# A change to a kernel

A Trainium2 kernel in raw Bass. Each change is traced through the code before it is run; then its result is given, and at the end why.

## The inputs

From the reference program:

~~~python
kernel_name = 'mk_recurrent_d2_jaxref_r8_cf61c7'
~~~

The reference program's inputs, by name, type and shape:

~~~text
L0_attn_x: float32 [1, 1024, 512]
L0_attn_Wqk_w: float32 [128, 512]
L0_attn_Wqk_b: float32 [128]
L0_attn_Wv_w: float32 [64, 512]
L0_attn_Wv_b: float32 [64]
L0_attn_Wo_w: float32 [512, 64]
L0_attn_Wo_b: float32 [512]
L0_ffn_W_base: float32 [512, 512]
L0_ffn_b_base: float32 [512]
L0_ffn_W_router: float32 [8, 512]
L0_ffn_A: float32 [8, 16, 512]
L0_ffn_B: float32 [8, 512, 16]
L1_attn_Wq: float32 [4096, 512]
L1_attn_Wk: float32 [1024, 512]
L1_attn_Wv: float32 [1024, 512]
L1_attn_Wo: float32 [512, 4096]
L1_attn_q_norm_w: float32 [128]
L1_attn_k_norm_w: float32 [128]
L1_ffn_w_up_codes: int32 [704512]
L1_ffn_w_up_absmax: float32 [11008]
L1_ffn_b_up: float32 [1376]
L1_ffn_w_up_lora_a: float32 [512, 16]
L1_ffn_w_up_lora_b: float32 [16, 1376]
L1_ffn_w_down_codes: int32 [704512]
L1_ffn_w_down_absmax: float32 [11008]
L1_ffn_b_down: float32 [512]
L1_ffn_w_down_lora_a: float32 [1376, 16]
L1_ffn_w_down_lora_b: float32 [16, 512]
~~~

## The kernel

This version passes the check below. Parts that the changes do not touch are left out, as marked.

~~~python
import math
import numpy as np
import concourse.bass as bass
from concourse import mybir
from contextlib import ExitStack
F32 = mybir.dt.float32
F32R = mybir.dt.float32r
I32 = mybir.dt.int32
ALU = mybir.AluOpType
ACT = mybir.ActivationFunctionType
AX = mybir.AxisListType
P = 128
TOK, D = 1024, 512
NT, KT = TOK // P, D // P
H0, E0 = 8, 8
NEXP, RANK0 = 8, 16
HKV, GRP, HD = 8, 4, 128
FF, RANK1 = 1376, 16
FT = -(-FF // P)
# ... lines 20 to 28 left out
UNITS, HEADS = 4, 4
NBX = UNITS * NT
W_H, W_L = 0, 5120
WOUT = KT * 768
QT = 10240
KTR = 12288
VN = 14336
PT = 16384
# ... lines 37 to 48 left out
C_BUP = C_QKW + 2
C_SLOPE = C_BUP + FT
C_ISL = C_SLOPE + HKV * GRP
C_EXP = C_ISL + HKV * 5
NCONST = C_EXP + 9
# ... lines 54 to 72 left out
DELTA_AT = {0: (3,), 1: (4,), 2: (5,), 3: (6,), 4: (7,), 5: (8,), 6: (9, 10)}
QK_FIRST = ((0, 0), (2, 0), (2, 1))
QK_THEN = ((1, 0), (3, 0), (3, 1), (0, 1), (1, 1))
T_A = {}
for _x in ([("QK",) + x for x in QK_FIRST] + [("VAR", t) for t in range(NT)] + [("QK",) + x for x in QK_THEN]):
# ... lines 78 to 84 stand in the diff
    FILL += [("B", _t, 0), ("B", _t, 1), ("X", _t), ("B", _t, 2), ("B", _t, 3), ("HN", _t)]
FILL_X = 24
PAIRS = 16
PAIRS_PRE = 2
def pair(n):
# ... lines 90 to 93 left out
HIGH_AT = {22: ("K", 0, 0), 23: ("K", 0, 1), 26: ("Q", 0, 0), 27: ("Q", 0, 1), 29: ("Q", 0, 2), 30: ("Q", 0, 3)}
LOW_AT = {24: ("K", 0, 0), 25: ("K", 0, 1), 27: ("Q", 0, 0), 28: ("Q", 0, 1), 30: ("Q", 0, 2), 31: ("Q", 0, 3)}
def token_items(s, first, last):
    return [(kind, s - d) for d, kind in enumerate(("OS", "OH", "WO", "LS", "LA", "XT")) if first <= s - d < last]
def head_items(s):
    return token_items(s, 0, EARLY) if s >= 0 else []
def unit_items(x):
# ... lines 101 to 103 left out
    seq = [("ST", 0)] + maxima[0]
# ... lines 105 to 109 left out
M_AT = {("SH", 0): 0}
# ... lines 111 to 113 left out
        M_AT[_i] = _k
# ... lines 115 to 119 left out
STEPS = NT * HKV
# ... lines 121 to 123 left out
def block_of(n):
    return ORDER[n % NT]
def slot_items(n):
    j = n % NT
    nk = block_of(n) + 1
    s1, s2, kv = n + 1 < STEPS, n + 2 < STEPS, n + NT < STEPS
    seq = []
# ... lines 131 to 167 left out
    else:
# ... lines 169 to 186 left out
        put("WO")
# ... lines 188 to 191 left out
        weights("Q", 2, 3)
        keys(5, 6, 7)
    put("QK", when=s2)
    ffn(STEPS - 2, ("FH", 0))
    ffn(STEPS - 1, ("FH", 1), "UP")
    put("E", "DB")
    ffn(STEPS - 2, ("FL", 0))
# ... lines 199 to 223 stand in the diff
S_BASE = S_PRO + 4
W_BASE = len(W_AT)
PV_BASE = UNITS * NT
OT_BASE = 0
EX_PRO = 0
EX_BASE = EX_PRO + 4
C_PRO = {("K", 0, 0): 0, ("K", 0, 1): 1, ("Q", 0, 0): 2, ("Q", 0, 1): 3, ("Q", 0, 2): 4, ("Q", 0, 3): 5,
         ("K", 1, 0): 6, ("K", 1, 1): 7}
def _tables():
    t, s, w, pv = T_BASE, S_BASE, W_BASE, PV_BASE
    c = len(C_PRO)
    sq = 8
    at = {}
# ... lines 237 to 268 left out
AT, T_LAST, S_END, W_END, PV_END, NCHUNK = _tables()
# ... lines 270 to 278 left out
def at(g, i, name):
    if isinstance(g, int):
        return AT[LOOP * g + i, name]
    step = AT[LOOP + i, name] - AT[i, name] if i >= 0 else AT[2 * LOOP + i, name] - AT[LOOP + i, name]
    return g * step + AT[i, name]
# ... lines 284 to 289 left out
def hold(eng, sem, value, passed):
    eng.wait_ge(sem, value)
    if not isinstance(value, int):
        eng.sem_inc(passed, 1)
class Tally:
    def __init__(self, eng, sem, passed):
        self.eng, self.sem, self.passed, self.base, self.n = eng, sem, passed, 0, 0
    def done(self, ins):
        ins.then_inc(self.sem, 1)
        self.n += 1
    def settle(self):
        hold(self.eng, self.sem, self.base + self.n, self.passed)
    def link(self, ins):
        self.done(ins)
        self.settle()
# ... lines 305 to 307 left out
def program(nc, x, w0, w1, codes, absmax, lora, consts, rows, rel, out):
    with ExitStack() as ctx:
        def sb(name, shape, dt=F32):
            return ctx.enter_context(nc.sbuf_tensor(name, shape, dt))
        def sem(name):
            return ctx.enter_context(nc.semaphore(name))
        x1_dram = nc.dram_tensor("x1_scratch", (TOK, D), F32, kind="Internal").ap()
        wd_dram = nc.dram_tensor("dequantised", (P, FT * 1024), F32, kind="Internal").ap()
        XT = sb("XT", [P, 2, KT, TOK], F32R)
# ... lines 317 to 322 left out
        REL = sb("REL", [P, TOK])
        RAW = sb("RAW", [P, 2, RAWC])
        QN = sb("QN", [P, 5 * HD])
        VS = sb("VS", [P, 4, HD])
        DQ = sb("DQ", [P, 4, DQN])
        C = sb("C", [P, NCONST])
        JUNK = sb("JUNK", [P, 10, HD], mybir.dt.bfloat16)
        NM = sb("NM", [P, 8])
        SM = sb("SM", [P, 8])
        RI = sb("RI", [P, 8])
        SQ = sb("SQ", [P, 2, 5])
        SQB = sb("SQB", [P, 2, 5])
        SQC = sb("SQC", [P, 2, 5])
        INV = sb("INV", [P, 2, 5])
        SLC = sb("SLC", [P, 4])
        QKW = sb("QKW", [P, 2])
        ST = sb("ST", [P, 2, 6])
# ... lines 340 to 345 stand in the diff
        MS = sb("MS", [P, 5])
        BQ = sb("BQ", [P, 4])
        RS = sb("RS", [P, 2, 8])
        ON = sb("ON", [P, 2, P])
        LA = DQ[:, :, :].rearrange("p a n -> p (a n)")
        HN = LA[:, 0:1024]
        ROWS = LA[:, 1536:1536 + NROWS]
# ... lines 353 to 355 left out
        XS = [PBF[:, t * D:(t + 1) * D] for t in range(4)]
        XN = [PBF[:, (4 + t) * D:(5 + t) * D] for t in range(4)]
        TMP = [PBF[:, (8 + t) * D:(9 + t) * D] for t in range(4)]
        PT0 = [PBF[:, k * HEADS * D:(k + 1) * HEADS * D] for k in range(2)]
        VF = K2F[:, 0:2048].rearrange("p (b h e) -> p b h e", b=NT, h=H0)
        X1 = [REL[:, 0:D], REL[:, D:2 * D], QN[:, 0:D], VS[:, :, :].rearrange("p a n -> p (a n)")] + XS
        X1N = [TMP[2], TMP[3], TMP[2], TMP[3]] + XN
        KN = [QN[:, 4 * HD:5 * HD]] + [K2F[:, 3072 + k * P:3200 + k * P] for k in range(3)]
# ... lines 364 to 370 left out
        S = [ctx.enter_context(nc.psum_tensor(f"S{k}", [P, 1024], F32)) for k in range(2)]
        T = [ctx.enter_context(nc.psum_tensor(f"T{k}", [P, 512], F32)) for k in range(2)]
        VB = ctx.enter_context(nc.psum_tensor("VB", [P, 512], F32))
        WB = ctx.enter_context(nc.psum_tensor("WB", [P, 512], F32))
# ... lines 375 to 386 left out
        t_full = sem("t_full")
        t_act = sem("t_act")
        t_free = sem("t_free")
        m_full = sem("m_full")
        m_free = sem("m_free")
        s_full = sem("s_full")
        s_free = sem("s_free")
        w_full = sem("w_full")
        w_free = sem("w_free")
        pv_done = sem("pv_done")
# ... lines 397 to 408 left out
        st_exp = sem("st_exp")
        sums_ready = sem("sums_ready")
        on_ready = sem("on_ready")
        vf_clear = sem("vf_clear")
        exp_done = sem("exp_done")
        probs_ready = sem("probs_ready")
        w_high = sem("w_high")
        split = sem("split")
        v_split = sem("v_split")
        squares0 = sem("squares0")
        k0_inv = sem("k0_inv")
        k0_ready = sem("k0_ready")
        squares = sem("squares")
        inv_ready = sem("inv_ready")
        qk_ready = sem("qk_ready")
        var_ready = sem("var_ready")
        rstd_ready = sem("rstd_ready")
# ... lines 426 to 431 stand in the diff
        row_exp = sem("row_exp")
        y_ready = sem("y_ready")
        y_tanh = sem("y_tanh")
        gate_done = sem("gate_done")
# ... lines 436 to 459 left out
        def kv(group, off, n):
            return R[:, KTR + off:KTR + off + n] if group % 2 == 0 else K2[:, off:off + n]
        def kvf(group, off, n):
            return kv(group, off, n).bitcast(F32)
        def w1_view(kind, k, base):
            a, n = w1_place(kind, k)
            if kind != "K":
                return r(base + a, n)
            return r(base + k * 1536, 1536).rearrange("p (k n) -> p k n", k=2)[:, :, 512:768]
        def raw_view(kind, q):
            v = RAW[:, q % 2, 0:512]
            return v.rearrange("p (k n) -> p k n", k=2) if kind == "K" else v
        def y_psum(u):
            if u in (4, 5):
# ... lines 474 to 479 stand in the diff
            return tile((FW_HI, FW_LO)[half][j])[:, kt * P:(kt + 1) * P]
        def down_weights(half, j):
            return tile((FW_HI, FW_LO)[half][j])[:, 512:1024]
        def delta_bank(j, down):
            return VB if down and j >= 2 else WB
        def r(off, n, p=P):
            return R[0:p, off:off + n]
# ... lines 487 to 489 left out
        def _(sp):
            sp.dma_start(C[:, :], consts).then_inc(in_const, 16)
# ... lines 492 to 502 left out
            for t in range(4, NT):
                sp.wait_ge(xn_ready, t - 3)
# ... lines 505 to 637 left out
            row = (FT - 1) * 1024 + 512
# ... lines 639 to 654 left out
                sp.wait_ge(out_y[tt], 32)
        @block.gpsimd
        def _(pool):
            e = nc.gpsimd
            ch = Tally(pool, p_chain, p_passed)
# ... lines 660 to 670 stand in the diff
                ch.link(e.tensor_tensor(RI[:, k:k + 1], SM[:, k:k + 1], C[:, C_EXP + 5:C_EXP + 6], ALU.pow))
                e.tensor_scalar(pb(m, a, 0, L), pb(m, a, 0, L), RI[:, k:k + 1], scale,
                                ALU.mult, ALU.mult).then_inc(probs_ready, 1)
            def inverse_rms(g, m, count, n):
                k = m % 2
                hold(pool, squares, count, p_passed)
                ch.link(e.tensor_scalar(SQB[:, k, 0:n], SQ[:, k, 0:n], 1.0 / HD, RMS_EPS, ALU.mult, ALU.add))
                ch.link(e.tensor_tensor(SQC[:, k, 0:n], SQB[:, k, 0:n], C[:, C_EXP:C_EXP + n], ALU.pow))
                e.tensor_tensor(INV[:, k, 0:n], SQC[:, k, 0:n], C[:, bass.ds(g * 5 + C_ISL, n)], ALU.mult)\
                    .then_inc(inv_ready, 1)
            def inverse_k(b):
                hold(pool, squares0, b + 1, p_passed)
                ch.link(e.tensor_scalar(SQK[:, 1, b:b + 1], SQK[:, 0, b:b + 1], 1.0 / HD, RMS_EPS, ALU.mult, ALU.add))
                e.tensor_tensor(SQK[:, 2, b:b + 1], SQK[:, 1, b:b + 1], C[:, C_EXP:C_EXP + 1], ALU.pow)\
                    .then_inc(k0_inv, 1)
# ... lines 686 to 690 left out
            e.memset(C[FF % P:P, C_BUP + FT - 1:C_BUP + FT], 1.0).then_inc(pad_set, 1)
# ... lines 692 to 695 left out
            for q in range(W0_VAR):
                src, hi, lo, n = L0_CHUNKS[q]
                low_half(q, hi, lo, n)
                rstd(3 + q)
            for q in range(W0_VAR, NL0):
                src, hi, lo, n = L0_CHUNKS[q]
# ... lines 702 to 714 left out
            for t in range(NT):
                hn = HN[:, t * P:(t + 1) * P].rearrange("p (n r) -> p n r", r=RANK0)
                weight = RT[:, 7, t * NEXP:(t + 1) * NEXP].unsqueeze(2).to_broadcast([P, NEXP, RANK0])
                e.tensor_tensor(hn, hn, weight, ALU.mult).then_inc(hn_ready, 1)
            def shift0(u):
# ... lines 720 to 722 left out
                hi = r(PT, 16)
                ch.link(e.tensor_copy(hi, MX[:, :]))
                hi = hi.bitcast(F32).rearrange("p (b h) -> p b h", b=4)
# ... lines 726 to 728 left out
            def add_bias0(t):
                hold(pool, w_free, W_AT["F", t] + 1, p_passed)
                g = G[:, t * D:(t + 1) * D]
                e.tensor_tensor(g, g, ROWS[:, R_BB:R_BB + D], ALU.add).then_inc(y_ready, 1)
            def gate0(t):
# ... lines 734 to 736 left out
                e.tensor_tensor(g, g, TMP[t % 2], ALU.add).then_inc(gate_done, 1)
            def w1_low(kind, group, k):
# ... lines 739 to 741 left out
                e.tensor_tensor(w1_view(kind, k, W_L), raw_view(kind, q), w1_view(kind, k, W_H).bitcast(F32),
                                ALU.subtract).then_inc(split, 1)
            def add_x(t):
                hold(pool, w_free, W_AT["WO", t] + 1, p_passed)
                hold(pool, in_x[t % 4], 16 * (t // 4 + 3), p_passed)
                e.tensor_tensor(X1[t], X1[t], G[:, t * D:(t + 1) * D], ALU.add).then_inc(x1_ready, 1)
            pool.wait_ge(in_rows, 16)
            for x in range(NBX):
# ... lines 750 to 753 left out
                for it in unit_items(x):
                    if it[0] == "MM" and it[2] == PAIRS - 1:
                        shift0(it[1])
                    elif it[0] == "HN":
                        add_bias0(it[1])
                        if it[1]:
                            gate0(it[1] - 1)
                    elif it[0] == "WO":
# ... lines 762 to 777 stand in the diff
                divide(0, a, P, EX_PRO + a + 1, 1.0)
            def slot(g, i):
                n0 = g * LOOP + i
                known = LOOP * g + i if isinstance(g, int) else i
                L = block_of(i + 1) * P + P
                for it in slot_items(known):
                    if it == "V":
                        b, group = (i - 1) % NT, (i - 1) // NT + 1
                        hold(pool, t_act, at(g, i - 1, "PKV") + 1, p_passed)
                        hold(pool, pv_done, g * 72 + (PV_BASE + (i - 1) // NT * 36), p_passed)
# ... lines 788 to 815 left out
            def add_x1(u):
# ... lines 817 to 820 left out
                e.tensor_tensor(xx, xx, G[:, u * D:(u + 1) * D], ALU.add).then_inc(out_done, 1)
# ... lines 822 to 826 left out
        def _(act):
            e = nc.scalar
            act.wait_ge(in_const, 16)
            def high_xt(k, t):
                act.wait_ge(t_full, k + 1)
                e.activation(XT[:, 0, :, t * P:(t + 1) * P], T[k % 2][:, :].rearrange("p (k n) -> p k n", k=KT),
                             ACT.Copy).then_inc(t_act, 1)
# ... lines 834 to 840 left out
            def qk_halves(i, blk, bank):
                if i >= 2:
                    act.wait_ge(t_free, T_A[("QK",) + (QK_FIRST + QK_THEN)[i - 2]] + 1)
                e.activation(TMP[2 + i % 2], bank[:, :], ACT.Identity, bias=BQ[:, blk:blk + 1],
                             scale=MS[:, 2:3] if blk < 2 else MS[:, 4:5]).then_inc(qk_part, 1)
# ... lines 846 to 868 left out
            def exp0(x, p):
# ... lines 870 to 872 left out
                e.activation(PT0[x % 2][:, p * 1024:(p + 1) * 1024], S[p][:, :], ACT.Exp).then_inc(st_exp, 1)
            def high_hn(t):
                k = M_AT["X", t]
                act.wait_ge(m_full, k + 1)
                if t >= 2:
                    act.wait_ge(w_full, W_AT["F", t - 2] + 1)
                e.activation(r(OT + t % 2 * 256, P), T[k % 2][:, 0:P], ACT.Copy).then_inc(m_high, 1)
            def tanh0(t):
# ... lines 881 to 883 left out
                e.activation(TMP[t % 2], G[:, t * D:(t + 1) * D], ACT.Tanh, scale=0.5).then_inc(y_tanh, 1)
            def sums0(u):
                act.wait_ge(pv_done, (u + 1) * NT)
                if u == 3:
                    act.wait_ge(m_full, M_AT["X", NT - 1] + 1)
                e.activation(SUMS[u], VB[:, :], ACT.Copy).then_inc(sums_ready, 1)
            def w1_high(kind, group, k):
                q = QL1 + C_PRO[kind, group, k]
                act.wait_ge(in_raw[q % 2], 16 * (q // 2 + 1))
                e.activation(w1_view(kind, k, W_H), raw_view(kind, q), ACT.Copy).then_inc(w_high, 1)
            def high_on(t, k, full, high):
                act.wait_ge(full, k + 1)
                if t >= 2:
                    act.wait_ge(w_full, W_AT["WO", t - 2] + 1)
                e.activation(r(PT + 1024 + t % 2 * 256, P), T[k % 2][:, 0:P], ACT.Copy).then_inc(high, 1)
            for x in range(NBX):
                for it in unit_items(x):
# ... lines 901 to 904 left out
                    elif it[0] == "HN":
                        t = it[1]
                        act.wait_ge(w_full, W_AT["F", t] + 1)
                        e.activation(G[:, t * D:(t + 1) * D], WB[:, :], ACT.Copy).then_inc(w_free, 1)
                    elif it[0] == "B" and it[2] == 2:
                        tanh0(it[1] - 1)
                    elif it[0] == "OH":
                        high_on(it[1], M_AT[it], m_full, m_high)
                    elif it[0] == "XT":
                        k, t = M_AT[it], it[1]
                        act.wait_ge(m_full, k + 1)
                        e.activation(XT[:, 0, :, t * P:(t + 1) * P], T[k % 2][:, :].rearrange("p (k n) -> p k n", k=KT),
                                     ACT.Copy).then_inc(m_high, 1)
                if x in HIGH_AT:
                    w1_high(*HIGH_AT[x])
                if x and x % NT == 0:
                    sums0(x // NT - 1)
# ... lines 922 to 933 stand in the diff
                e.activation(VS[:, (m - 2) % 4, :], tk[:, HD:2 * HD], ACT.Copy).then_inc(t_act, 1)
            def high_q(m, tq, bq):
                act.wait_ge(t_full, tq)
                e.activation(r(QT + m % 2 * 1024, 512), bq[:, :], ACT.Copy, scale=QKW[:, 0:1]).then_inc(t_act, 1)
            def high_k(group, b, tk, bk):
                act.wait_ge(t_full, tk)
                e.activation(kv(group, b * P, P), bk[:, 0:P], ACT.Copy, scale=QKW[:, 1:2]).then_inc(t_act, 1)
            def exp1(m, a, L, count):
                act.wait_ge(s_free, count)
# ... lines 943 to 976 stand in the diff
                for ln in todo.get((jj, part), ()):
                    chunk = g * 4 + i // 4
                    to = {0: 1, 4: 2}.get(ln, 3)
                    if ln == 0:
                        act.wait_ge(in_codes, (chunk + 1) * 16)
                        act.wait_ge(out_dq, chunk * 16 + 16)
                    if ln > 1 and to == 3:
                        act.wait_ge(line_used, chunk * 6 + {2: 1, 3: 2, 5: 3, 6: 4, 7: 5}[ln])
                    if ln == 1:
                        act.wait_ge(dq_scaled, chunk + 1)
                    sc, bi = LINES[ln]
                    e.activation(DQ[:, to, :], CODES, ACT.Copy, scale=sc, bias=bi).then_inc(line, 1)
            def slot(g, i):
                known = LOOP * g + i if isinstance(g, int) else i
                n0 = g * LOOP + i
                L = block_of(i + 1) * P + P
                for it in slot_items(known):
                    if it[0] == "T":
                        kb = it[1]
                        c = at(g, i, ("PV", kb))
                        act.wait_ge(t_full, at(g, i, it) + 1)
                        act.wait_ge(pv_done, c - 2)
                        e.activation(r(PT + AT[i, ("PV", kb)] % 3 * 1024, 512), T[AT[known, it] % 2][:, :],
                                     ACT.Copy).then_inc(t_act, 1)
# ... lines 1001 to 1007 stand in the diff
                    elif it == "PKV":
                        if known == 0:
                            act.wait_ge(out_x1[3], 16)
                        squares_k(i + 2, at(g, i, "PKV") + 1, T[AT[known, "PKV"] % 2])
                    elif it == "QK":
                        high_q(i + 2, at(g, i, "QT") + 1, T[AT[known, "QT"] % 2])
                        if (known, "KT") in AT:
                            high_k(i // NT + 1, i % NT, at(g, i, "KT") + 1, T[AT[known, "KT"] % 2])
                    elif it == "E":
                        act.wait_ge(pv_done, at(g, i, ("PV", block_of(i))) + 1)
                        e.activation(r(OT + i % 2 * 1024, 512), VB[:, :], ACT.Copy).then_inc(ot_high, 1)
                    elif it[0] == "CH":
# ... lines 1020 to 1024 left out
                        elif c == 0:
                            act.wait_ge(t_full, at(g, i - 1, "WO") + 1)
                        act.wait_ge(in_raw[(QL1 + AT[known, it]) % 2], raw_count(g, i, it))
                        e.activation(w1_view(kind, c, W_H), raw_view(kind, QL1 + AT[known, it]), ACT.Copy).then_inc(w_high, 1)
                    elif it[0] == "FA":
# ... lines 1030 to 1032 left out
                        e.activation(r(dst, n, STACK), T[AT[known, it] % 2][0:STACK, 0:n], ACT.Copy).then_inc(t_act, 1)
                    elif it == "FB":
                        act.wait_ge(in_lora, 16 * 12)
                        e.activation(r(BU, FT * P, STACK), RAWF[0:STACK, 0:FT * P], ACT.Copy).then_inc(stack_high, 1)
                        e.activation(r(BD, D, STACK), VSF[0:STACK, :], ACT.Copy).then_inc(stack_high, 1)
# ... lines 1038 to 1045 left out
            def high_tile(j):
                act.wait_ge(delta_added, 2 * max(j, FT - 1 if j == FT - 2 else 0) + 2)
                e.activation(tile(FW_HI[j]), STAGE[j % 4], ACT.Copy).then_inc(fw_high, 1)
            def relu(u):
                k, j = up_at(u), u % FT
                act.wait_ge(t_full, k + 1)
                if u >= 2:
                    act.wait_ge(t_free, up_at(u - 2) + 1)
                if u == FT - 1:
                    act.wait_ge(pad_set, 1)
                e.activation(PBF[:, 2048 + u % 2 * 512:2560 + u % 2 * 512], T[k % 2][:, :], ACT.Relu,
                             bias=C[:, C_BUP + j:C_BUP + j + 1]).then_inc(t_act, 1)
# ... lines 1058 to 1078 left out
        def _(dve):
# ... lines 1080 to 1204 left out
            hi = r(PT + 1024, 16)
            ch.link(e.tensor_copy(hi, MX[:, :]))
            hi = hi.bitcast(F32).rearrange("p (b h) -> p b h", b=4)
# ... lines 1208 to 1252 left out
            def gated_output(t):
                dve.wait_ge(gate_done, t + 1)
                dve.wait_ge(w_full, W_AT["WO", t] + 1)
                g = G[:, t * D:(t + 1) * D]
                e.scalar_tensor_tensor(g, WB[:, :], 0.5, g, ALU.mult, ALU.mult).then_inc(w_free, 1)
            def stats_x1(t):
                dve.wait_ge(x1_ready, t + 1)
                if t >= 2:
                    dve.wait_ge(xn_ready, NT + t - 1)
                stats(NT + t, X1[t])
            def apply_x1(t):
                if t in (2, 3):
                    dve.wait_ge(m_full, M_AT["XT", t - 2] + 1)
                elif t == 4:
                    dve.wait_ge(pv_done, PV_BASE)
                apply(NT + t, X1[t], X1N[t])
# ... lines 1269 to 1271 left out
            for x in range(NBX):
                for it in unit_items(x):
# ... lines 1274 to 1281 left out
                    elif it[0] == "OS":
                        if it[1] == 0:
                            dve.wait_ge(bo_high, 1)
                            e.tensor_tensor(R[32:64, PT + 2048:PT + 2560], ROWS[32:64, R_BO:R_BO + D],
                                            R[32:64, PT + 2048:PT + 2560].bitcast(F32), ALU.subtract).then_inc(bo_low, 1)
# ... lines 1287 to 1292 left out
                    elif it[0] == "LS":
                        stats_x1(it[1])
                    elif it[0] == "LA":
                        apply_x1(it[1])
                    elif it[0] == "XT":
                        k, t = M_AT[it], it[1]
                        dve.wait_ge(m_high, H_AT[it] + 1)
                        e.tensor_tensor(XT[:, 1, :, t * P:(t + 1) * P], T[k % 2][:, :].rearrange("p (k n) -> p k n", k=KT),
                                        XT[:, 0, :, t * P:(t + 1) * P].bitcast(F32), ALU.subtract).then_inc(m_free, 1)
            def copy_k(tcount, tk, tprev):
# ... lines 1303 to 1315 stand in the diff
                        .then_inc(qk_ready, 1)
            def low_q(m, tq, bq):
                o = QT + m % 2 * 1024
                dve.wait_ge(t_act, tq)
                e.scalar_tensor_tensor(r(o + 512, 512), bq[:, :], QKW[:, 0:1], rf(o, 512), ALU.mult, ALU.subtract)\
                    .then_inc(t_free, 1)
            def low_k(group, b, tk, bk):
                dve.wait_ge(t_act, tk)
                e.scalar_tensor_tensor(kv(group, TOK + b * P, P), bk[:, 0:P], QKW[:, 1:2], kvf(group, b * P, P),
                                       ALU.mult, ALU.subtract).then_inc(t_free, 1)
            def bias_max(m, a, L, scount, bank):
                hold(dve, s_full, scount, v_passed)
                k = m % 2 * 4 + a
                e.tensor_tensor_reduce(out=pb(m, a, 0, L), in0=bank[:, 0:L], in1=REL[:, TOK - L:TOK],
                                       scale=SLC[:, a:a + 1], scalar=3.0e38, op0=ALU.add, op1=ALU.min,
                                       accum_out=NM[:, k:k + 1]).then_inc(s_free, 1)
            def low_pt(k, c, bank, kc):
# ... lines 1333 to 1355 stand in the diff
                if kind == "OS":
                    dve.wait_ge(t_act, T_AT[x] + 1)
                    normalise(t, T_AT[x], t_full, t_free)
                elif kind == "OH":
                    dve.wait_ge(t_act, T_AT[x] + 1)
                    low_on(t, T_AT[x], t_free)
                elif kind == "WO":
# ... lines 1363 to 1374 stand in the diff
                    low_k(0, t, T_AT[x] + 1, T[T_AT[x] % 2])
                elif kind == "SQ":
                    if t == 0:
                        dve.wait_ge(out_x1[2], 16)
                    scale_q0(t)
                elif kind == "QT":
                    low_q(t, T_AT[x] + 1, T[T_AT[x] % 2])
                elif kind == "S0":
                    for k in range(4):
                        dve.wait_ge(out_x1[k], 32)
# ... lines 1385 to 1391 stand in the diff
                chunk = g * 4 + i // 4
                if jj == 0 and part == 0 and not (isinstance(g, int) and LOOP * g + i == 0):
                    dve.wait_ge(in_absmax, chunk * 16)
                    e.tensor_tensor(DQ[:, 1, :], DQ[:, 1, :], DQ[:, 3, :], ALU.mult).then_inc(dq_scaled, 1)
                todo = {(1, 0): (1,), (1, 1): (2,), (2, 0): (3,), (2, 1): (5,), (3, 0): (6,), (3, 1): (7,)}
                for ln in todo.get((jj, part), ()):
                    dve.wait_ge(line, chunk * 8 + ln + 1)
                    b, op = (1, ALU.min) if ln < 4 else (2, ALU.max)
                    if ln not in (1, 5):
                        dve.wait_ge(line_used, chunk * 6 + {2: 1, 3: 2, 6: 4, 7: 5}[ln])
                    e.tensor_tensor(DQ[:, b, :], DQ[:, b, :], DQ[:, 3, :], op).then_inc(line_used, 1)
                if (jj, part) == (3, 1):
# ... lines 1404 to 1406 left out
                    dve.wait_ge(dq_selected, chunk + 1)
            def slot(g, i):
                known = LOOP * g + i if isinstance(g, int) else i
                n0 = g * LOOP + i
                L = block_of(i + 1) * P + P
                for it in slot_items(known):
# ... lines 1413 to 1423 left out
                    elif it == "WO":
                        dve.wait_ge(t_full, at(g, i, "WO") + 1)
                        t = block_of(i - 1)
                        dve.wait_ge(t_free, at(g, i, "WO"))
                        y, part = G[:, t * D:(t + 1) * D], T[AT[known, "WO"] % 2][:, :]
                        if known <= NT:
                            e.tensor_copy(y, part).then_inc(t_free, 1)
                        else:
                            e.tensor_tensor(y, y, part, ALU.add).then_inc(t_free, 1)
# ... lines 1433 to 1435 left out
                    elif it == "QN":
                        if known + NT < STEPS:
                            scale_qk(i + 2, n0 + 3, at(g, i, "PKV") + 1)
                        else:
                            dve.wait_ge(t_full, at(g, i - 1, "QT") + 1)
# ... lines 1441 to 1527 left out
        def _(pe):
            e = nc.tensor
            def mm3(dst, lh, ll, rh, rl, start, stop):
                e.matmul(dst, lh, rh, start=start, stop=False)
                e.matmul(dst, lh, rl, start=False, stop=False)
                return e.matmul(dst, ll, rh, start=False, stop=stop)
            def xt(half, kt, a, n):
                return XT[:, half, kt, a:a + n]
            def ring(k):
                if isinstance(k, int) and k < 2:
                    return
                pe.wait_ge(t_free, k - 1)
# ... lines 1540 to 1675 left out
            def turn_on(t, k, full):
                pe.wait_ge(on_ready, t + 1)
                e.transpose(T[k % 2][:, 0:P], ON[:, t % 2, :], IDENT).then_inc(full, 1)
            def output0(t, low, count):
                pe.wait_ge(w_free, W_AT["WO", t])
# ... lines 1681 to 1685 left out
                pe.wait_ge(low, count)
                o = PT + 1024 + t % 2 * 256 + P
                e.matmul(WB[:, :], r(o, P), r(WO0_H, D), start=False, stop=False)
                e.matmul(WB[:, :], r(o, P), r(WO0_L, D), start=False, stop=True).then_inc(w_full, 1)
# ... lines 1690 to 1692 left out
            for x in range(NBX):
                for it in unit_items(x):
# ... lines 1695 to 1711 left out
                    elif it[0] == "OH":
                        mring(M_AT[it])
                        pe.wait_ge(m_free, M_AT["OS", it[1]] + 1)
                        turn_on(it[1], M_AT[it], m_full)
                    elif it[0] == "WO":
                        output0(it[1], m_free, M_AT["OH", it[1]] + 1)
                    elif it[0] == "XT":
                        mring(M_AT[it])
                        turn_x(M_AT[it], X1N[it[1]], NT + it[1] + 1, m_full)
            values0(NBX - 1)
            def ring0(k):
                if k >= T_OUT + 2:
# ... lines 1724 to 1745 stand in the diff
                    last = e.transpose(bank[:, a * P:(a + 1) * P], QN[:, a * HD:(a + 1) * HD], IDENT)
                last.then_inc(t_full, 1)
            def transpose_k(k, bank, src):
                ring(k)
                e.transpose(bank[:, 0:P], src, IDENT).then_inc(t_full, 1)
            def scores1(m, a, L, wait_s, wait_t, bank):
                if a == 0:
                    pe.wait_ge(t_free, wait_t)
                if wait_s is not None:
                    pe.wait_ge(s_free, wait_s)
                q = QT + m % 2 * 1024 + a * P
                for c in range(0, L, 512):
                    w = min(512, L - c)
                    last = mm3(bank[:, c:c + w], r(q, P), r(q + 512, P), kv(m // NT, c, w), kv(m // NT, TOK + c, w),
                               True, True)
# ... lines 1761 to 1776 stand in the diff
                    if kind == "OS":
                        turn_sums(b, k, t_full)
                    elif kind == "OH":
                        pe.wait_ge(t_free, T_AT["OS", b] + 1)
# ... lines 1781 to 1796 stand in the diff
                pe.wait_ge(t_free, at(g, i, ("T", kb)) + 1)
                if kb == 0:
                    if not (isinstance(g, int) and LOOP * g + i == 0):
                        pe.wait_ge(ot_low, g * LOOP + i + OT_BASE)
                    if i % NT < 2:
                        pe.wait_ge(v_split, g * LOOP + i // NT * NT + (1 if i % NT == 0 else NT))
                o = PT + AT[i, ("PV", kb)] % 3 * 1024
                v = 2 * TOK + kb * P
                mm3(VB[:, :], kv(i // NT, v, P), kv(i // NT, v + TOK, P), r(o, 512), r(o + 512, 512),
                    kb == 0, kb == block_of(i)).then_inc(pv_done, 1)
            def output1(g, i, count_ot, k, bank):
# ... lines 1808 to 1816 left out
            def slot(g, i):
                known = LOOP * g + i if isinstance(g, int) else i
                L = block_of(i + 1) * P + P
                started = False
                for it in slot_items(known):
# ... lines 1822 to 1829 left out
                    elif it[0] == "T":
# ... lines 1831 to 1836 left out
                        bank = T[AT[known, it] % 2]
# ... lines 1838 to 1933 left out
def kernel(**inputs):
# ... lines 1935 to 1942 left out
    stacked, bias = [], []
# ... lines 1944 to 2004 left out
~~~

## The check

Each version is built for the chip and then run in the instruction-level simulator with its race detector on. The run must end, and the outputs must be finite and agree with the reference within bounds. A version can fail by a data race, a semaphore race, a deadlock, NaN or inf, wrong values, a read of memory that it has not written, or a refusal by the build. The simulator fills memory that was never written with NaN and refuses most reads of bytes that still belong to an earlier tile.

## Change 1, to the kernel above

~~~diff
--- before.py
+++ after.py
@@ -78,7 +78,8 @@
     T_A[_x] = NT + len(T_A)
 EARLY = 4
 W_AT = {}
-for _x in ([("F", t) for t in range(NT)] + [("WO", t) for t in range(EARLY)] + [("PQ", 0)] + [("WO", t) for t in range(EARLY, NT)] + [("PQ", 1)]):
+for _x in ([("F", t) for t in range(NT)] + [("WO", t) for t in range(EARLY)]
+           + [("WO", t) for t in range(EARLY, NT)] + [("PQ", 1)]):
     W_AT[_x] = len(W_AT)
 FILL = [("X", 0), ("HN", 0)]
 for _t in range(1, NT):
@@ -199,25 +200,22 @@
     ffn(STEPS - 1, ("FL", 1))
     return seq
 T_LN0, T_OUT = 0, 24
-KV_STEP = (0, 0, 1, 2, 6, 7, 8, 10)
-SC_STEP = (1, 1, 2, 3, 7, 8, 9, 11)
-KT_STEP = (2, 3, 4, 5, 8, 9, 10, 11)
-TAIL_STEPS = 12
-def tail_items(k):
-    seq = [("XT", EARLY - 1), ("KV", 0), ("PQ", 0)] if k == 0 else []
-    seq += token_items(EARLY + k, EARLY, NT)
-    if k == 9:
-        seq.append(("PQ", 1))
-    seq += [("SC", b) for b in range(NT) if SC_STEP[b] == k]
-    if k == 11:
-        seq.append(("SQ", 1))
-    seq += [("KT", b) for b in range(NT) if KT_STEP[b] == k]
-    seq += [("KV", b) for b in range(1, NT) if KV_STEP[b] == k]
-    return seq + {1: [("SQ", 0)], 2: [("QT", 0)], 11: [("S0", 0), ("QT", 1)]}.get(k, [])
-TAIL = [x for k in range(TAIL_STEPS) for x in tail_items(k)]
+TAIL = [("XT", EARLY - 1), ("KV", 0), ("OS", 4), ("KV", 1), ("VL", 0), ("OH", 4), ("OS", 5), ("KV", 2), ("VL", 1), ("WO", 4),
+        ("OH", 5), ("OS", 6), ("KV", 3), ("SC", 0), ("LS", 4), ("WO", 5), ("OH", 6), ("OS", 7), ("VL", 2),
+        ("SC", 1), ("KT", 0), ("LA", 4), ("LS", 5), ("WO", 6), ("OH", 7), ("SC", 2), ("KT", 1), ("XT", 4),
+        ("LA", 5), ("LS", 6), ("WO", 7), ("PQ", 0), ("VL", 3), ("SC", 3), ("KT", 2), ("XT", 5), ("LA", 6),
+        ("LS", 7), ("KV", 4), ("KT", 3), ("XT", 6), ("VL", 4), ("SQ", 0), ("LA", 7), ("KV", 5), ("SC", 4),
+        ("QT", 0), ("XT", 7), ("VL", 5), ("KT", 4), ("KV", 6), ("SC", 5), ("PQ", 1), ("KT", 5), ("KV", 7),
+        ("VL", 6), ("SC", 6), ("KT", 6), ("S0", 0), ("VL", 7), ("SC", 7), ("KT", 7), ("SQ", 1), ("QT", 1)]
+KV_FREE = {}
+for _x in TAIL:
+    if _x[0] in ("VL", "SC"):
+        KV_FREE[_x] = len(KV_FREE)
+def kv_bank(b):
+    return b % 2, b % 4 // 2 * 512
 T_AT = {}
 for _x in TAIL:
-    if _x[0] in ("OS", "OH", "XT", "KT", "KV", "QT"):
+    if _x[0] in ("OS", "OH", "XT", "KT", "QT"):
         T_AT[_x] = T_OUT + len(T_AT)
 T_BASE = T_OUT + len(T_AT)
 S_PRO = 16
@@ -340,6 +338,7 @@
         MV = sb("MV", [P, 2, 2])
         VE = sb("VE", [P, 2])
         RSTD = sb("RSTD", [P, 2])
+        NB = sb("NB", [P, 2])
         SQK = sb("SQK", [P, 3, 8])
         MX = sb("MX", [P, 16])
         MH = sb("MH", [P, 2, 2, 16])
@@ -426,6 +425,11 @@
         xn_ready = sem("xn_ready")
         ones_set = sem("ones_set")
         bo_high = sem("bo_high")
+        kv_full = sem("kv_full")
+        kv_high = sem("kv_high")
+        kv_free = sem("kv_free")
+        q0_full = sem("q0_full")
+        q0_free = sem("q0_free")
         bo_low = sem("bo_low")
         x1_ready = sem("x1_ready")
         row_ready = sem("row_ready")
@@ -474,6 +478,9 @@
                 return (VB, WB)[u - 4][:, :]
             a = u % 4 if u < 4 else u - 6
             return S[a // 2][:, a % 2 * D:(a % 2 + 1) * D]
+        def kv_psum(b, lo, hi):
+            k, o = kv_bank(b)
+            return S[k][:, o + lo:o + hi]
         def tile(block):
             return R[:, block * 1024:(block + 1) * 1024] if block < 21 else K2[:, (block - 21) * 1024:(block - 20) * 1024]
         def up_weights(half, j, kt):
@@ -660,11 +667,16 @@
             def low_half(q, hi, lo, n, np_=P):
                 hold(pool, w_high, q + 1, p_passed)
                 e.tensor_tensor(r(lo, n, np_), RAW[0:np_, q % 2, 0:n], rf(hi, n, np_), ALU.subtract).then_inc(split, 1)
-            def rstd(t):
+            def rstd(t, bias=False):
                 k = t % 2
                 hold(pool, var_ready, t + 1, p_passed)
                 ch.link(e.tensor_scalar(VE[:, k:k + 1], MV[:, k, 1:2], 1.0, LN_EPS, ALU.mult, ALU.add))
-                e.tensor_tensor(RSTD[:, k:k + 1], VE[:, k:k + 1], C[:, C_EXP:C_EXP + 1], ALU.pow).then_inc(rstd_ready, 1)
+                root = e.tensor_tensor(RSTD[:, k:k + 1], VE[:, k:k + 1], C[:, C_EXP:C_EXP + 1], ALU.pow)
+                if bias:
+                    ch.link(root)
+                    ch.link(e.tensor_tensor(NB[:, k:k + 1], MV[:, k, 0:1], RSTD[:, k:k + 1], ALU.mult))
+                    root = e.tensor_scalar(NB[:, k:k + 1], NB[:, k:k + 1], -1.0, 0.0, ALU.mult, ALU.add)
+                root.then_inc(rstd_ready, 1)
             def divide(m, a, L, count, scale):
                 k = m % 2 * 4 + a
                 hold(pool, exp_done, count, p_passed)
@@ -762,16 +774,15 @@
                         add_x(it[1])
                     elif it[0] == "LS":
                         rstd(NT + it[1])
-            for k in range(TAIL_STEPS):
-                for kind, t in tail_items(k):
-                    if kind == "WO":
-                        add_x(t)
-                    elif kind == "LS":
-                        rstd(NT + t)
-                    elif kind == "KV":
-                        inverse_k(t)
-                    elif kind == "PQ":
-                        inverse_rms(0, t, 4 * t + 4, 4)
+            for kind, t in TAIL:
+                if kind == "WO":
+                    add_x(t)
+                elif kind == "LS":
+                    rstd(NT + t, True)
+                elif kind == "KV":
+                    inverse_k(t)
+                elif kind == "PQ":
+                    inverse_rms(0, t, 4 * t + 4, 4)
             w1_low("K", 1, 0)
             w1_low("K", 1, 1)
             for a in range(4):
@@ -922,12 +933,11 @@
                 if x == FILL_X:
                     tanh0(NT - 1)
             sums0(UNITS - 1)
-            def sum_squares(m, wcount, k):
-                act.wait_ge(w_full, wcount)
+            def sum_squares(m, full, count, bank):
+                act.wait_ge(full, count)
                 for a in range(4):
-                    e.activation(JUNK[:, m % 2 * 5 + a, :], WB[:, a * HD:(a + 1) * HD], ACT.Square,
+                    e.activation(JUNK[:, m % 2 * 5 + a, :], bank[:, a * HD:(a + 1) * HD], ACT.Square,
                                  accum_out=SQ[:, m % 2, a:a + 1]).then_inc(squares, 1)
-                return k
             def squares_k(m, tcount, tk):
                 act.wait_ge(t_full, tcount)
                 e.activation(JUNK[:, m % 2 * 5 + 4, :], tk[:, 0:HD], ACT.Square, accum_out=SQ[:, m % 2, 4:5]).then_inc(squares, 1)
@@ -943,34 +953,41 @@
                 k = m % 2 * 4 + a
                 e.activation(pb(m, a, 0, L), pb(m, a, 0, L), ACT.Exp, scale=-1.0, bias=NM[:, k:k + 1],
                              accum_out=SM[:, k:k + 1]).then_inc(exp_done, 1)
-            for s in range(TAIL_STEPS):
-                for x in tail_items(s):
-                    kind, b = x
-                    if kind == "OS":
-                        act.wait_ge(t_act, T_AT[x])
-                        act.sem_inc(t_act, 1)
-                    elif kind == "OH":
-                        high_on(b, T_AT[x], t_full, t_act)
-                    elif kind == "XT":
-                        high_xt(T_AT[x], b)
-                    elif kind == "PQ":
-                        sum_squares(b, W_AT[x] + 1, None)
-                    elif kind == "KV":
-                        k = T_AT[x]
-                        act.wait_ge(t_full, k + 1)
-                        e.activation(JUNK[:, b % 2 * 5 + 4, :], T[k % 2][:, 0:HD], ACT.Square,
-                                     accum_out=SQK[:, 0, b:b + 1]).then_inc(squares0, 1)
-                        e.activation(kv(0, 2 * TOK + b * P, P), T[k % 2][:, HD:2 * HD], ACT.Copy).then_inc(t_act, 1)
-                    elif kind == "KT":
-                        high_k(0, b, T_AT[x] + 1, T[T_AT[x] % 2])
-                    elif kind == "QT":
-                        high_q(b, T_AT[x] + 1, T[T_AT[x] % 2])
-                    elif kind == "S0":
-                        for a in range(4):
-                            exp1(0, a, P, a + 1)
-                    if x == ("KV", NT - 1):
+            def apply_act(t):
+                k = t % 2
+                act.wait_ge(rstd_ready, NT + t + 1)
+                act.wait_ge(x1_ready, t + 1)
+                if t == EARLY:
+                    act.wait_ge(pv_done, PV_BASE)
+                e.activation(X1N[t], X1[t], ACT.Identity, bias=NB[:, k:k + 1], scale=RSTD[:, k:k + 1]).then_inc(xn_ready, 1)
+            for x in TAIL:
+                kind, b = x
+                if kind == "OS":
+                    act.wait_ge(t_act, T_AT[x])
+                    act.sem_inc(t_act, 1)
+                elif kind == "OH":
+                    high_on(b, T_AT[x], t_full, t_act)
+                elif kind == "LA":
+                    apply_act(b)
+                elif kind == "XT":
+                    high_xt(T_AT[x], b)
+                elif kind == "PQ":
+                    sum_squares(b, (q0_full, w_full)[b], (1, W_AT["PQ", 1] + 1)[b], (VB, WB)[b])
+                elif kind == "KV":
+                    act.wait_ge(kv_full, b + 1)
+                    e.activation(JUNK[:, b % 2 * 5 + 4, :], kv_psum(b, 0, HD), ACT.Square, accum_out=SQK[:, 0, b:b + 1])\
+                        .then_inc(squares0, 1)
+                    e.activation(kv(0, 2 * TOK + b * P, P), kv_psum(b, HD, 2 * HD), ACT.Copy).then_inc(kv_high, 1)
+                    if b == NT - 1:
                         w1_high("K", 1, 0)
                         w1_high("K", 1, 1)
+                elif kind == "KT":
+                    high_k(0, b, T_AT[x] + 1, T[T_AT[x] % 2])
+                elif kind == "QT":
+                    high_q(b, T_AT[x] + 1, T[T_AT[x] % 2])
+                elif kind == "S0":
+                    for a in range(4):
+                        exp1(0, a, P, a + 1)
             def lines(g, i, part):
                 jj = i % 4
                 todo = {(1, 0): (0, 1), (1, 1): (2,), (2, 0): (3, 4), (2, 1): (5,), (3, 0): (6,), (3, 1): (7,)}
@@ -1001,7 +1018,7 @@
                     elif it[0] == "EX":
                         exp1(i + 1, it[1], L, at(g, i, ("S", it[1])) + (1 - S_PRO))
                     elif it == "PQ":
-                        sum_squares(i + 2, at(g, i, "PQ") + 1, None)
+                        sum_squares(i + 2, w_full, at(g, i, "PQ") + 1, WB)
                     elif it == "WO":
                         act.wait_ge(t_act, at(g, i, "WO"))
                         act.sem_inc(t_act, 1)
@@ -1303,13 +1320,13 @@
                 dve.wait_ge(t_act, tcount)
                 dve.wait_ge(t_full, tprev)
                 e.tensor_copy(QN[:, 4 * HD:5 * HD], tk[:, 0:HD]).then_inc(t_free, 1)
-            def scale_qk(m, icount, tcopy):
+            def scale_qk(m, icount, tcopy, bank=WB, free=w_free):
                 dve.wait_ge(inv_ready, icount)
                 k = m % 2
                 q = e.tensor_tensor(QN[:, 0:4 * HD].rearrange("p (a n) -> p a n", a=4),
-                                    WB[:, :].rearrange("p (a n) -> p a n", a=4),
+                                    bank[:, :].rearrange("p (a n) -> p a n", a=4),
                                     INV[:, k, 0:4].unsqueeze(2).to_broadcast([P, 4, HD]), ALU.mult)
-                q.then_inc(w_free, 1)
+                q.then_inc(free, 1)
                 if tcopy is not None:
                     dve.wait_ge(t_free, tcopy)
                     e.tensor_scalar(QN[:, 4 * HD:5 * HD], QN[:, 4 * HD:5 * HD], INV[:, k, 4:5], None, ALU.mult)\
@@ -1333,23 +1350,21 @@
                 dve.wait_ge(t_act, k)
                 o = PT + kc % 3 * 1024
                 e.tensor_tensor(r(o + 512, 512), bank[:, :], rf(o, 512), ALU.subtract).then_inc(t_free, 1)
-            def copies0(b):
-                k = T_AT["KV", b]
-                dve.wait_ge(t_act, k + 1)
+            def low_v0(b):
+                dve.wait_ge(kv_high, b + 1)
+                e.tensor_tensor(kv(0, 3 * TOK + b * P, P), kv_psum(b, HD, 2 * HD), kvf(0, 2 * TOK + b * P, P),
+                                ALU.subtract).then_inc(kv_free, 1)
+            def scale0(b):
+                dve.wait_ge(kv_high, b + 1)
+                dve.wait_ge(k0_inv, b + 1)
                 if b >= 4:
                     dve.wait_ge(t_full, T_AT["KT", b - 4] + 1)
-                ch.done(e.tensor_copy(KN[b % 4], T[k % 2][:, 0:HD]))
-                e.tensor_tensor(kv(0, 3 * TOK + b * P, P), T[k % 2][:, HD:2 * HD], kvf(0, 2 * TOK + b * P, P),
-                                ALU.subtract).then_inc(t_free, 1)
-            def scale0(b):
-                dve.wait_ge(k0_inv, b + 1)
-                ch.settle()
-                e.tensor_scalar(KN[b % 4], KN[b % 4], SQK[:, 2, b:b + 1], None, ALU.mult).then_inc(k0_ready, 1)
+                e.tensor_scalar(KN[b % 4], kv_psum(b, 0, HD), SQK[:, 2, b:b + 1], None, ALU.mult).then_inc(kv_free, 1)
             def scale_q0(m):
                 if m:
                     dve.wait_ge(t_full, T_AT["QT", m - 1] + 1)
-                scale_qk(m, m + 1, None)
-                dve.wait_ge(w_free, W_AT["PQ", m] + 1)
+                scale_qk(m, m + 1, None, (VB, WB)[m], (q0_free, w_free)[m])
+                dve.wait_ge(*((w_free, W_AT["PQ", 1] + 1) if m else (q0_free, 1)))
                 dve.sem_inc(qk_ready, 1)
             for x in TAIL:
                 kind, t = x
@@ -1363,12 +1378,10 @@
                     gated_output(t)
                 elif kind == "LS":
                     stats_x1(t)
-                elif kind == "LA":
-                    apply_x1(t)
                 elif kind == "XT":
                     low_xt(T_AT[x], t)
-                elif kind == "KV":
-                    copies0(t)
+                elif kind == "VL":
+                    low_v0(t)
                 elif kind == "SC":
                     scale0(t)
                 elif kind == "KT":
@@ -1385,7 +1398,7 @@
                     dve.wait_ge(out_dq, 16)
                     for a in range(4):
                         bias_max(0, a, P, S_PRO + a + 1, S[a % 2])
-            dve.wait_ge(t_free, T_BASE)
+            dve.wait_ge(kv_free, 2 * NT)
             dve.sem_inc(v_split, NT)
             def combine(g, i, part):
                 jj = i % 4
@@ -1724,22 +1737,24 @@
                     pe.wait_ge(t_free, k - 1)
                 else:
                     pe.wait_ge(m_free, M_END)
-            def project_q(row, wait_w, chunk):
-                pe.wait_ge(w_free, wait_w)
+            def project_q(row, wait_w, chunk, bank=WB, full=w_full):
+                if wait_w is not None:
+                    pe.wait_ge(w_free, wait_w)
                 for kt in range(KT):
                     pe.wait_ge(split, chunk(kt) + (QL1 + 1))
                     c = kt * 768
-                    last = mm3(WB[:, :], xt(0, kt, row * P, P), xt(1, kt, row * P, P), r(W_H + c, 512),
+                    last = mm3(bank[:, :], xt(0, kt, row * P, P), xt(1, kt, row * P, P), r(W_H + c, 512),
                                r(W_L + c, 512), kt == 0, kt == KT - 1)
-                last.then_inc(w_full, 1)
-            def project_kv(row, k, bank, chunk):
-                ring(k)
+                last.then_inc(full, 1)
+            def project_kv(row, k, bank, chunk, full=t_full):
+                if k is not None:
+                    ring(k)
                 pe.wait_ge(split, chunk + (QL1 + 1))
                 for kt in range(KT):
                     c = kt * 768 + 512
                     last = mm3(bank[:, 0:256], xt(0, kt, row * P, P), xt(1, kt, row * P, P), r(W_H + c, 256),
                                r(W_L + c, 256), kt == 0, kt == KT - 1)
-                last.then_inc(t_full, 1)
+                last.then_inc(full, 1)
             def transpose_q(k, bank):
                 ring(k)
                 for a in range(4):
@@ -1761,16 +1776,30 @@
                 last.then_inc(s_full, 1)
             for x in TAIL:
                 kind, b = x
-                if kind == "PQ":
+                if kind == "PQ" and b == 0:
+                    pe.wait_ge(sums_ready, UNITS)
+                    project_q(block_of(b), None, lambda kt: C_PRO["Q", 0, kt], VB, q0_full)
+                elif kind == "PQ":
+                    pe.wait_ge(t_free, T_AT["XT", block_of(b)] + 1)
                     project_q(block_of(b), W_AT[x], lambda kt: C_PRO["Q", 0, kt])
+                elif kind == "KV":
+                    if b < EARLY - 1:
+                        pe.wait_ge(m_free, M_AT["XT", b] + 1)
+                    else:
+                        pe.wait_ge(t_free, T_AT["XT", b] + 1)
+                    if b >= 4:
+                        pe.wait_ge(kv_free, max(KV_FREE["VL", b - 4], KV_FREE["SC", b - 4]) + 1)
+                    else:
+                        pe.wait_ge(st_exp, 2 * NBX)
+                    project_kv(b, None, kv_psum(b, 0, 2 * HD), C_PRO["K", 0, 1], kv_full)
                 elif kind == "WO":
                     output0(b, t_free, T_AT["OH", b] + 1)
                 elif kind == "S0":
                     for a in range(4):
                         if a < 2:
-                            pe.wait_ge(st_exp, 2 * NBX)
+                            pe.wait_ge(kv_free, max(KV_FREE["VL", 4 + a], KV_FREE["SC", 4 + a]) + 1)
                         scores1(0, a, P, a - 1 if a >= 2 else None, max(T_AT["KT", 0], T_AT["QT", 0]) + 1, S[a % 2])
-                elif kind in ("OS", "OH", "XT", "KV", "KT", "QT"):
+                elif kind in ("OS", "OH", "XT", "KT", "QT"):
                     k = T_AT[x]
                     if kind in ("OS", "OH", "XT") or k < T_OUT + 2:
                         ring0(k)
@@ -1781,16 +1810,12 @@
                         turn_on(b, k, t_full)
                     elif kind == "XT":
                         turn_x(k, X1N[b], NT + b + 1, t_full)
-                    elif kind == "KV":
-                        if b < EARLY - 1:
-                            pe.wait_ge(m_free, M_AT["XT", b] + 1)
-                        else:
-                            pe.wait_ge(t_free, T_AT["XT", b] + 1)
-                        project_kv(b, k, T[k % 2], C_PRO["K", 0, 1])
                     elif kind == "KT":
                         pe.wait_ge(k0_ready, b + 1)
                         transpose_k(k, T[k % 2], KN[b % 4])
                     else:
+                        if b:
+                            pe.wait_ge(kv_free, 2 * NT)
                         pe.wait_ge(qk_ready, b + 1)
                         transpose_q(k, T[k % 2])
             def values1(g, i, kb):
~~~

### Trace

1. Hunks in order.
 - `W_AT` drops `("PQ", 0)`, so `PQ,1` becomes 16 and `W_BASE` 17.
 - `TAIL` becomes a literal list. `VL` is a new kind, `KV_FREE` and `kv_bank` are new, and `KV` leaves `T_AT`.
 - New SBUF tensor `NB`; new semaphores `kv_full`, `kv_high`, `kv_free`, `q0_full`, `q0_free`; `kv_psum` places K/V projections in `S`.
 - Pool: `rstd` gains a bias chain, and the tail loop walks `TAIL`.
 - ACT: `sum_squares` takes a bank, `apply_act` is new, and `KV` reads `kv_psum`.
 - DVE: `scale_qk` takes a bank. `copies0` splits into `low_v0` and a new `scale0`; `LA` is removed; the final wait becomes `kv_free`.
 - PE: `project_q` may use `VB`, `project_kv` uses `S`, and S0, KV and QT waits change.

2. Slot numbers. `T_AT` gives XT3=24, OS4=25, OH4=26, OS5=27, OH5=28, OS6=29, OH6=30, OS7=31, KT0=32, OH7=33, KT1=34, XT4=35, KT2=36, XT5=37, KT3=38, XT6=39, QT0=40, XT7=41, KT4..KT7=42..45, QT1=46, so `T_BASE` is 47. `KV_FREE` gives VL0=0, VL1=1, SC0=2, VL2=3, SC1=4, SC2=5, VL3=6, SC3=7, VL4=8, SC4=9, VL5=10, SC5=11, VL6=12, SC6=13, VL7=14, SC7=15. The total of 16 equals `2 * NT`.

3. W ring. WO4..WO7 are 12..15. WO4 waits `w_free` 12, given by WO3. PQ1 waits `w_free` 16, given by WO7's `gated_output`. `scale_q0(1)` raises it to 17, and its own wait is `W_AT["PQ", 1] + 1` = 17. The counts close.

4. PSUM reuse by KV. Is a half bank overwritten while it is read? A half of `S[k]` is 512 fp32, one 2 KiB bank. KV0..3 take four distinct banks after `pe.wait_ge(st_exp, 2 * NBX)`. KV4 waits max(0,2)+1 = 3, KV5 waits 5, KV6 waits 6 and KV7 waits 8, each covering both DVE readers of the older block. ACT reads with Square, then with Copy, which increments `kv_high`. The Trainium skill's page on PSUM says the ScalarE queue is strict FIFO, and DVE waits `kv_high` b+1, so ACT and DVE do not meet on the bank. Closed by `dve.wait_ge(kv_high, b + 1)`.

5. VB for PQ0. Its last reader is `sums0(3)`, and PE waits `sums_ready` for UNITS = 4. The next VB writer is `PV` in the loop. PE passes QT0 before that only after `qk_ready` 1, which DVE raises after `q0_free` 1. Closed.

6. Normalisation on ACT. For t=4, Pool links RSTD, links the product and writes `NB[:, 0]` with `rstd_ready` on its last instruction; ACT waits 13. Are `xn_ready` increments from two engines unordered? DVE's twelfth is awaited by PE in XT3 (`NT + b + 1` = 12), and ACT's XT3 waits for that transpose through `t_full` before LA4, so 13 follows 12. LS6 reuses slot 0 after `xn_ready` 13 and LS7 after 14. `NB` is [P, 2], and the Identity bias and scale are [P, 1] operands in SBUF, legal for ACTIVATE. Closed.

7. S0. Scores for a=0 write `S[0][:, 0:128]`, the bank of KV4, after `kv_free` max(8,9)+1 = 10. For a=1 the wait is 12, covering KV5. KV6 and KV7 sit in the other halves. The later wait `kv_free, 2 * NT` before QT1 covers those. These numbers close.

8. The handshake from scaled K to its transpose. The old `scale0` ended in `.then_inc(k0_ready, 1)`. The new line is:
 `e.tensor_scalar(KN[b % 4], kv_psum(b, 0, HD), SQK[:, 2, b:b + 1], None, ALU.mult).then_inc(kv_free, 1)`.
 The instruction increments only `kv_free`. On PE the context under `elif kind == "KT":` is unchanged:
 `pe.wait_ge(k0_ready, b + 1)` then `transpose_k(k, T[k % 2], KN[b % 4])`.
 Is there another increment of `k0_ready`? `inverse_k` increments `k0_inv`; `low_v0` increments `kv_free`; ACT's KV increments `squares0` and `kv_high`; `low_k` increments `t_free`. The DVE dispatcher for SC calls only `scale0(t)`, and the branch after it is KT. The tail loop adds no `sem_inc` on `k0_ready`. Before the change the removed increment supplied exactly one per block, 1..8. No printed line supplies it now, and `k0_ready` is still declared and starts at 0.

9. Follow the first trip. PE runs XT3, KV0, KV1, OH4, KV2, WO4 and so on up to OS7 at `TAIL` position 17, each fed by earlier items. At position 20, KT0, ring slot 32, `ring(32)` needs `t_free` 31: OH6 is slot 30 and its DVE part is at position 16, so that passes. Then `k0_ready >= 1` is required while the value is 0. DVE has done SC0 (position 13), which moved `kv_free` to 3, then VL2 and SC1, which bring it to 5, and it goes to KT0: `low_k` waits `t_act` 33. ACT at KT0 waits `t_full` 33, which only PE's transpose gives. PE therefore waits for ever, ACT and DVE wait on PE, and Pool stops in `add_x(6)` for the `w_free` of WO6, position 23, which PE never issues. No later item can release the wait.

10. Does another fault come sooner? Up to position 20 the new accesses are KV0..KV3 in `S`, their ACT copies, and VL0..VL2 and SC0, SC1. `KN[0]` is `QN[:, 512:640]`, outside `X1[2]`, which is `QN[:, 0:D]`. `KN[1]` lies in K2F 3200 and up by the printed formula for k=1, clear of `VF` at 0:2048; what else lies there is left out. DVE reads PSUM with one tensor input in `scale0` and in `low_v0`, so both operands are legal. Whether omitted lines still name `("PQ", 0)` or `T_AT["KV", ...]` is not visible, so nothing rests on it.

11. Weighing. The missing `k0_ready` increment is certain on every schedule and is met at the first K transpose of the tail. Bank reuse, the VB handover and the two-engine `xn_ready` counts close. The forecast is a hang, with PE waiting on `k0_ready` 1; only an increment in an omitted line could change it, and the passing code's one-per-block count leaves no room for one.

Verdict before the run: it deadlocks (chance of passing: 4 in 100).

### Result

The version deadlocked.

~~~text
DeadlockException: Deadlock detected!
simulate(): machine quiescent with 11 timeline(s) still parked — deadlock:
  Core 0: PE is stuck at I-10529 (EventSemaphore, just before kernel.py:1765): k0_ready (Sem161) is 0 and must be >= 1. Nothing found on this core adds to it.
  Core 0: SP is stuck at I-121 (DMACopy, kernel.py:543): x1_ready (Sem176) is 6 and must be >= 7. PL I-677 (TensorTensor, kernel.py:759) would add 1, but comes 5 instructions after I-668, where PL is stuck; 1 more instruction would add to it.
  Core 0: ACT is stuck at I-2839 (Activation, kernel.py:950): t_full (Sem128) is 32 and must be >= 33. PE I-10530 (Matmult, kernel.py:1765) would add 1, but comes 1 instruction after I-10529, where PE is stuck; 566 more instructions would add to it.
  Core 0: PL is stuck at I-668 (TensorScalarPtr, kernel.py:673): var_ready (Sem165) is 13 and must be >= 14. DVE I-6382 (BNStatsAggregate, kernel.py:1102) would add 1, but comes 3 instructions after I-6377, where DVE is stuck; 2 more instructions would add to it.
  Core 0: DVE is stuck
~~~

## Trying a fix

Step 8 found it: `k0_ready` is 0 because `scale0` now increments only `kv_free`. ACT's `t_full` 32 fits step 9; Pool waits for `var_ready` 14 in `rstd`, not in `add_x(6)`. PE must wait for SC's own `kv_free` count. The DVE line is cut.

~~~diff
--- before.py
+++ after.py
@@ -1812,5 +1812,5 @@
                         turn_x(k, X1N[b], NT + b + 1, t_full)
                     elif kind == "KT":
-                        pe.wait_ge(k0_ready, b + 1)
+                        pe.wait_ge(kv_free, KV_FREE["SC", b] + 1)
                         transpose_k(k, T[k % 2], KN[b % 4])
                     else:
~~~

`KV_FREE` numbers every VL and SC in DVE order, so KT0 needs 3, KT1 5 and KT7 16; each SC precedes its KT in `TAIL`. The count includes the write of `KN[b % 4]`, and all increments come from DVE, as with `t_free`. No count or tensor is added. The remaining risk is a fault behind the hang: the later tail, the loop's numbering from 47 and 17, or a use in lines left out. Chance of passing: 77 in 100.

The patched version passed the check.

The run confirms that the hang is gone and that nothing behind it fails the check; it was not run on a chip. The patch cures the fault: PE again waits for the write of `KN[b % 4]`. It gives up no overlap, since the count for `("SC", b)` covers nothing that follows it on DVE, and keeps all of the change. The declaration `k0_ready = sem("k0_ready")` now has no use in the printed lines and can go if no omitted line uses it.

## Why change 1 failed

The rule that decides the case is that a wait for at least a count needs increments that reach it. It comes from the code and the message. Before the change, the `.then_inc(k0_ready, 1)` at the end of `scale0` met each wait. The Trainium skill's PSUM page gives VectorE a strict FIFO queue, with engine-attached updates firing on completion, so a count reached on `kv_free` vouches for the write. The skill's page on debugging hangs names unsatisfiable semaphore waits as a cause, so a chip would hang too.

The trace in hindsight. The forecast was right. Step 8 decided it: the KT wait on `k0_ready` had lost its only increment. The message settles the doubt in step 11 about an omitted increment, and the patched version passes.

Step 9 is false in "Pool stops in `add_x(6)` for the `w_free` of WO6". LS5 stands at position 22, before WO6 at 23, and DVE never reaches it. Pool therefore stops in `rstd(13)`, as the message shows. Step 9 also reverses PE's two waits at KT0: `pe.wait_ge(k0_ready, b + 1)` comes first, and `ring(32)` is called after it, inside `transpose_k`, so PE does not get as far as the wait for `t_free` 31. The hang is the same.

Step 10 is false in "`KN[1]` lies in K2F 3200 and up by the printed formula for k=1". `KN[1]` is the k=0 entry, `K2F[:, 3072:3200]`. It remains clear of `VF` at 0:2048. Step 10's list of new accesses up to position 20 is also incomplete: LS4 at position 14 makes Pool run `rstd(12, True)`, which writes `NB[:, 0:1]`. Pool got past it to `rstd(13)`, so the forecast is not affected.

Step 10 left the omitted lines open and rested nothing on them.

To carry over. When a rewritten instruction's `then_inc` moves to another semaphore, look up every wait on the old one and confirm that each still has a producer or has moved to the matching count on the new one.
